# A change to a kernel

A Trainium2 kernel in raw Bass. Each change is traced through the code before it is run; then its result is given, and at the end why.

## The inputs

From the reference program:

~~~python
kernel_name = 'mk_conv_preact_d4_conv_nchw32_28bf94'
~~~

The reference program's inputs, by name, type and shape:

~~~text
x: float32 [16, 32, 128, 128]
L0_conv_A_a: float32 [128, 128]
L0_conv_A_m: float32 [128, 128]
L0_conv_beta: float32 [3]
L0_conv_W_add: float32 [128, 128]
L0_conv_W_mod: float32 [128, 128]
L0_conv_W1: float32 [128, 256]
L0_conv_b1: float32 [128]
L0_conv_w2: float32 [128]
L0_conv_b2: float32 [1]
L1_conv_offset_conv_w: float32 [18, 32, 3, 3]
L1_conv_offset_conv_b: float32 [18]
L1_conv_gn_offset_w: float32 [18]
L1_conv_gn_offset_b: float32 [18]
L1_conv_in_proj_w: float32 [36, 9]
L1_conv_conv1d_w: float32 [18, 4]
L1_conv_conv1d_b: float32 [18]
L1_conv_x_proj_w: float32 [33, 18]
L1_conv_dt_proj_w: float32 [18, 1]
L1_conv_dt_proj_b: float32 [18]
L1_conv_A_log: float32 [18, 16]
L1_conv_A_b_log: float32 [18, 16]
L1_conv_D_ssm: float32 [18]
L1_conv_out_proj_w: float32 [9, 18]
L1_conv_altho: float32 []
L1_conv_dsc_w: float32 [32, 32, 9, 1]
L1_conv_dsc_b: float32 [32]
L1_conv_gn_w: float32 [32]
L1_conv_gn_b: float32 [32]
L2_conv_weight: float32 [32, 32, 3, 3]
L2_conv_bias: float32 [32]
L3_conv_conv1_w: float32 [32, 160, 3, 3]
L3_conv_conv1_b: float32 [32]
L3_conv_conv2_w: float32 [32, 32, 3, 3]
L3_conv_conv2_b: float32 [32]
L3_conv_conv3_w: float32 [32, 32, 3, 3]
L3_conv_conv3_b: float32 [32]
L3_conv_conv4_w: float32 [32, 32, 3, 3]
L3_conv_conv4_b: float32 [32]
L3_conv_conv5_w: float32 [32, 32, 3, 3]
L3_conv_conv5_b: float32 [32]
L3_conv_conv6_w: float32 [32, 32, 3, 3]
L3_conv_conv6_b: float32 [32]
L3_conv_conv7_w: float32 [32, 32, 3, 3]
L3_conv_conv7_b: float32 [32]
L3_conv_deconv1_w: float32 [32, 32, 2, 2]
L3_conv_deconv1_b: float32 [32]
L3_conv_deconv2_w: float32 [32, 32, 2, 2]
L3_conv_deconv2_b: float32 [32]
L3_conv_deconv3_w: float32 [32, 32, 2, 2]
L3_conv_deconv3_b: float32 [32]
~~~

## The kernel

This version passes the check below. Parts that the changes do not touch are left out, as marked.

~~~python
from contextlib import ExitStack
import concourse.bass as bass
from concourse import mybir
F32 = mybir.dt.float32
BF16 = mybir.dt.bfloat16
ACT = mybir.ActivationFunctionType
ALU = mybir.AluOpType
AX = mybir.AxisListType
P = 128
T = 32
H = 128
W = 128
# ... lines 13 to 28 left out
def at(first, n=1):
    return bass.ds(first, n)
def norm_table(nc, stage, x, table, pair_mean, B):
    C = x.shape[1]
# ... lines 33 to 35 left out
    with ExitStack() as ctx:
# ... lines 37 to 42 left out
        sq = m.sb("sq", [P, B])
# ... lines 44 to 52 left out
        block = ctx.enter_context(nc.Block())
        @block.sync
        def _(sp):
            sp.dma_start(pm[:, :], pair_mean).then_inc(s_pm, 16)
            with sp.Fori(0, B // 2) as j:
                for u in range(2):
                    sp.wait_ge(s_free, j * 2 + u + 1)
                    sp.dma_start(xt[:, u, :], image[at(j * 2 + u), :, :].rearrange("b p n -> p (b n)")).then_inc(s_load[u], 16)
            sp.wait_ge(s_tab, 2)
            sp.dma_start(table.rearrange("b p s -> p b s"), out[:, :, :]).then_inc(s_out, 16)
            sp.wait_ge(s_out, 16)
# ... lines 64 to 94 left out
        def _(pe):
            pe.wait_ge(s_pm, 16)
            pe.wait_ge(s_mv, 1)
            pe.matmul(ps[:, 0:2 * B], pm[:, :], mv[:, :, :].rearrange("p b s -> p (b s)"), start=True, stop=True).then_inc(s_mm, 1)
        @block.scalar
        def _(act):
            act.wait_ge(s_v, 3)
            act.activation(dev[:, :], var[:, :], ACT.Sqrt, bias=eps[:, 0:1]).then_inc(s_sqrt, 1)
# ... lines 103 to 105 left out
def layer0(nc, x, table, step_table, own_term, ident, aaT, amT, beta, waT, wmT, wuT, wvT, b1, w2, b2, out, B):
    G = 4
# ... lines 108 to 110 left out
    R = 32
# ... lines 112 to 116 left out
    with ExitStack() as ctx:
# ... lines 118 to 138 left out
        gn = m.sb("gn", [P, 2, 2, 2])
# ... lines 140 to 157 left out
        ot = m.sb("ot", [P, 2, G, P])
# ... lines 159 to 163 left out
        stored = [m.sem("stored0"), m.sem("stored1")]
# ... lines 165 to 170 left out
        block = ctx.enter_context(nc.Block())
        @block.sync
        def _(sp):
# ... lines 174 to 182 left out
            def load(i, u):
                sp.dma_start(xs[:, u, :, :], xg[at(i)].rearrange("i c t d -> (i c) t d")).then_inc(x_in[u], 16)
                sp.dma_start(gn[:, u, :, :], tg[at(i), :, 0, :].broadcast_to([P, 2, 2])).then_inc(x_in[u], 16)
                sp.dma_start(stp[:, u, :], step_table[at(i), :].broadcast_to([P, 1 + G])).then_inc(x_in[u], 16)
            def store(i, u):
                sp.wait_ge(out_ready, i + 1)
                sp.dma_start(og[at(i)].rearrange("i c t d -> (i c) t d"), ot[:, u, :, :]).then_inc(stored[u], 16)
# ... lines 190 to 206 left out
        def _(v):
            v.memset(w2z[:, :], 0.0).then_inc(zeroed, 1)
            v.wait_ge(zeroed, 1)
# ... lines 210 to 215 left out
            v.tensor_reduce(bsm[:, 1:2], bex[:, :], AX.X, ALU.add).then_inc(beta_max, 1)
# ... lines 217 to 236 left out
        def _(g):
            g.memset(sums[:, G - 1, :], 0.0).then_inc(sum_done, G)
            for u in range(2):
                g.memset(ot[:, u, 0, 0:1], 0.0).then_inc(stored[u], 16)
            def step_sums(i, u, first, last):
                for r in range(first, last):
                    if maker[r] == "g":
# ... lines 244 to 246 left out
                        g.tensor_tensor(mx[:, r % QB, :, :, :], pv[:, u, :, :].unsqueeze(1).broadcast_to([P, 4, G, P]),
                                        rows.broadcast_to([P, 4, G, P]), ALU.add).then_inc(g_sums, 1)
            def running_mean(n, jn, un):
# ... lines 250 to 254 left out
                for t in range(G):
# ... lines 256 to 258 left out
                    g.tensor_tensor(sums[:, t, :], before, hT[:, un, t, :], ALU.add).then_inc(sum_done, 1)
# ... lines 260 to 269 left out
            def finish(i, u, pair):
                g.wait_ge(z_ready, i + 1)
                g.wait_ge(stored[u], pair * 16 + 16)
                g.tensor_tensor(ot[:, u, :, :], zs[:, :, :], xs[:, u, :, :], ALU.add).then_inc(out_ready, 1)
# ... lines 274 to 288 left out
        def _(act):
            act.wait_ge(beta_max, 1)
            act.activation(bex[:, :], bt[:, :], ACT.Exp, bias=bsm[:, 0:1]).then_inc(beta_exp, 1)
# ... lines 292 to 295 left out
            def normalise(n, jn, un):
                act.wait_ge(x_in[un], jn * 48 + 48)
                for k in range(2):
                    ins = act.activation(h[:, un, 2 * k:2 * k + 2, :], xs[:, un, 2 * k:2 * k + 2, :], ACT.Identity,
                                         scale=gn[:, un, k, 0:1], bias=gn[:, un, k, 1:2])
                ins.then_inc(h_ready, 1)
# ... lines 302 to 304 left out
            def copy_projections(n, jn, un):
# ... lines 306 to 308 left out
                act.activation(puN[:, un, :, :], p_t[:, :], ACT.Identity, scale=-1.0, bias=nb1[:, 0:1]).then_inc(pu_ready, 1)
            def copy_corrections(n, jn, un):
                act.wait_ge(cor_done, n + 1)
                act.activation(cb[:, un, :], p_m[:, 0:G], ACT.Identity, scale=own[:, 0:1], bias=b2c[:, 0:1]).then_inc(cb_ready, 1)
# ... lines 313 to 315 left out
            def sigmoids(i, u):
                act.wait_ge(cb_ready, i + 1)
                act.wait_ge(dot_done, i * R + (R + QB))
                for t in range(G):
                    ins = act.activation(sg[:, t, :], p_s[:, 512 * u + P * t:512 * u + P * (t + 1)], ACT.Sigmoid,
                                         bias=cb[:, u, t:t + 1])
# ... lines 322 to 335 left out
            def group(i, u, following, before):
                act.wait_ge(pu_ready, i + 1)
                for r in range(R):
# ... lines 339 to 348 left out
                    if maker[r] == "a":
                        act.wait_ge(dot_done, i * R + (r + 1))
                        for q in range(4):
                            for t in range(G):
                                ins = act.activation(mx[:, r % QB, q, t, :], pv[:, u, t, :], ACT.Relu,
                                                     bias=puP[:, u, t, R * q + r:R * q + r + 1])
# ... lines 355 to 429 left out
def conv_layer(nc, stage, x, table, weights, bias, out, B, residual):
    C, WP = T, W + 2
    keep = out.shape[1]
    QR = H // 4
    RR = 512 // W
    NS = QR // RR
    with ExitStack() as ctx:
        m = Memory(nc, ctx, stage)
        img = m.sb("img", [P, 2, H, WP])
        gn = m.sb("gn", [3 * C, 2, 2])
        wt = m.sb("wt", [P, 3, C])
        bc = m.sb("bc", [P, 1])
        res = m.sb("res", [P, 2, QR * W]) if residual else None
        ot = m.sb("ot", [P, 2, QR * W])
        acc = m.bank("acc", NS)
        w_in, zeroed, norm_done, conv_done, evac_done = (m.sem(n) for n in ("w_in", "zeroed", "norm_done", "conv_done", "evac_done"))
        img_in = [m.sem("img_in0"), m.sem("img_in1")]
        res_in = [m.sem("res_in0"), m.sem("res_in1")]
        stored = [m.sem("stored0"), m.sem("stored1")]
        block = ctx.enter_context(nc.Block())
        @block.sync
        def _(sp):
            sp.dma_start(wt[:, :, :], weights).then_inc(w_in, 16)
            for g in range(4):
                sp.dma_start(bc[C * g:C * (g + 1), :], bias.rearrange("(p a) -> p a", a=1)).then_inc(w_in, 16)
            sp.wait_ge(zeroed, 2)
            def load(b, u):
                for dy in range(3):
                    lo, hi = max(0, 1 - dy), min(H, H + 1 - dy)
                    part = slice(C * dy, C * (dy + 1))
                    sp.dma_start(img[part, u, lo:hi, 1:W + 1],
                                 x[at(b), :, lo + dy - 1:hi + dy - 1, :].rearrange("b c h w -> (b c) h w")).then_inc(img_in[u], 16)
                    sp.dma_start(gn[part, u, :], table.rearrange("b (c q) s -> b c q s", c=C)[at(b), :, 0, :].rearrange("b c s -> (b c) s")).then_inc(img_in[u], 16)
                if residual:
                    for q in range(4):
                        sp.dma_start(res[C * q:C * (q + 1), u, :],
                                     x[at(b), :, QR * q:QR * (q + 1), :].rearrange("b c h w -> (b c) (h w)")).then_inc(res_in[u], 16)
            def store(b, u):
                sp.wait_ge(evac_done, b * NS + 2 * NS)
                for q in range(4):
                    sp.dma_start(out[at(b), :, QR * q:QR * (q + 1), :].rearrange("b c h w -> (b c) (h w)"),
                                 ot[C * q:C * q + keep, u, :]).then_inc(stored[u], 16)
            load(0, 0)
            load(1, 1)
            with sp.Fori(0, B // 2 - 1) as j:
                for u in range(2):
                    store(j * 2 + u, u)
                    load(j * 2 + u + 2, u)
            for u in range(2):
                store(B - 2 + u, u)
            for u in range(2):
                sp.wait_ge(stored[u], (B // 2 + 1) * 64)
        @block.scalar
        def _(act):
            with act.Fori(0, B // 2) as j:
                for u in range(2):
                    act.wait_ge(img_in[u], j * 96 + 96)
                    def norm(part, rows):
                        v = img[part, u, rows, 1:W + 1]
                        return act.activation(v, v, ACT.Identity, scale=gn[part, u, 0:1], bias=gn[part, u, 1:2])
                    norm(slice(C, 2 * C), slice(0, 1))
                    norm(slice(2 * C, 3 * C), slice(0, 1))
                    norm(slice(0, 2 * C), slice(H - 1, H))
                    for k in range(NS):
                        ins = norm(slice(0, 3 * C), slice(max(1, k * H // NS), min(H - 1, (k + 1) * H // NS)))
                    ins.then_inc(norm_done, 1)
        @block.tensor
        def _(pe):
            pe.wait_ge(w_in, 80)
            with pe.Fori(0, B // 2) as j:
                for u in range(2):
                    pe.wait_ge(norm_done, j * 2 + u + 1)
                    for k in range(NS):
                        pe.wait_ge(evac_done, j * (2 * NS) + (u * NS + k + 1))
                        for dx in range(3):
                            for q in range(4):
                                r0 = QR * q + RR * k
                                ins = pe.matmul(acc[C * q:C * (q + 1), 512 * k:512 * (k + 1)], wt[:, dx, :],
                                                img[:, u, r0:r0 + RR, dx:dx + W], start=dx == 0, stop=dx == 2,
                                                tile_position=(0, C * q))
                        ins.then_inc(conv_done, 1)
        @block.vector
        def _(v):
            v.memset(img[:, 0, :, :], 0.0).then_inc(zeroed, 1)
            v.memset(img[:, 1, :, :], 0.0).then_inc(zeroed, 1)
            v.memset(ot[:, 0, 1:2], 0.0).then_inc(evac_done, NS)
            v.memset(ot[:, 0, 2:3], 0.0).then_inc(stored[0], 64)
            v.memset(ot[:, 1, 0:1], 0.0).then_inc(stored[1], 64)
            v.wait_ge(w_in, 80)
            with v.Fori(0, B // 2) as j:
                for u in range(2):
                    v.wait_ge(stored[u], j * 64 + 64)
                    if residual:
                        v.wait_ge(res_in[u], j * 64 + 64)
                    for k in range(NS):
                        v.wait_ge(conv_done, j * (2 * NS) + (u * NS + k + 1))
                        sl = slice(512 * k, 512 * (k + 1))
                        if residual:
                            ins = v.scalar_tensor_tensor(out=ot[:, u, sl], in0=acc[:, sl], scalar=bc[:, 0:1], in1=res[:, u, sl],
                                                         op0=ALU.add, op1=ALU.add)
                        else:
                            ins = v.tensor_scalar(ot[:, u, sl], acc[:, sl], bc[:, 0:1], None, ALU.add)
                        ins.then_inc(evac_done, 1)
K = 9
L = H * W
LC = 512
NC = L // LC
HALO = 3
def sequences(nc, off, table, gw, gb, seq, B):
    HB = B // 2
    R = HB * K
    SEG = 8
    n_seg = NC // SEG
    rows = SEG * LC // W
    offk = off.rearrange("b c h w -> b c (h w)")
    tb = table.rearrange("b (c q) s -> b c q s", c=off.shape[1])
    with ExitStack() as ctx:
# ... lines 547 to 554 left out
        t_in, zeroed, sc_mul, sc_ready, tanh_done, flip_done = (m.sem(n) for n in "t_in zeroed sc_mul sc_ready tanh_done flip_done".split())
        offset_in = [m.sem("offset_in0"), m.sem("offset_in1")]
        stored = [m.sem("stored0"), m.sem("stored1")]
        block = ctx.enter_context(nc.Block())
# ... lines 559 to 564 left out
        def _(sp):
            for b in range(HB):
                part = slice(K * b, K * (b + 1))
                for hf in range(2):
                    sp.dma_start(tab[part, hf, :], tb[hf * HB + b, 0:K, 0, :]).then_inc(t_in, 16)
                sp.dma_start(wb[part, 0:1], gw.rearrange("(p a) -> p a", a=1)[0:K]).then_inc(t_in, 16)
                sp.dma_start(wb[part, 1:2], gb.rearrange("(p a) -> p a", a=1)[0:K]).then_inc(t_in, 16)
            for n, (hf, g) in enumerate(steps):
                u = n % 2
                if n >= 2:
                    sp.wait_ge(tanh_done, n - 1)
                for b in range(HB):
                    sp.dma_start(shifts[K * b:K * (b + 1), u, :], offk[hf * HB + b, 0:K, g * SEG * LC:(g + 1) * SEG * LC]).then_inc(offset_in[u], 16)
        @block.scalar
        def _(act):
            act.wait_ge(zeroed, 1)
            for d in range(2):
                for hf in range(2):
                    act.dma_start(seq[(d * 2 + hf) * NC, :, 0:HALO], zero[:, :]).then_inc(stored[0], 16)
            act.wait_ge(sc_ready, 2)
            for n, (hf, g) in enumerate(steps):
                u = n % 2
                act.wait_ge(offset_in[u], 16 * HB * (n // 2 + 1))
                if n >= 2:
                    act.wait_ge(stored[u], 64 * (n // 2) + (64 if u == 0 else 0))
                src = shifts[:, u, :].rearrange("p (h pair w) -> p h w pair", pair=2, w=W)
                dst = fwd[:, u, :].rearrange("p (h w pair) -> p h w pair", pair=2, w=W)
                act.activation(dst, src, ACT.Tanh, scale=sc[:, hf, 0:1], bias=sc[:, hf, 1:2]).then_inc(tanh_done, 1)
                act.wait_ge(flip_done, n + 1)
                c = g * SEG
                for d, tile, first in ((0, fwd, c), (1, bwd, NC - c - SEG)):
                    t = tile[:, u, :].rearrange("p (c n) -> p c n", n=LC)
                    act.dma_start(seq_at(d, hf, first, SEG)[:, :, HALO:], t).then_inc(stored[u], 16)
                    k = min(SEG, NC - 1 - first)
                    act.dma_start(seq_at(d, hf, first + 1, k)[:, :, 0:HALO], t[:, 0:k, LC - HALO:]).then_inc(stored[u], 16)
            for u in range(2):
                act.wait_ge(stored[u], 64 * (len(steps) // 2) + (64 if u == 0 else 0))
        @block.vector
        def _(v):
            v.memset(zero[:, :], 0.0).then_inc(zeroed, 1)
            v.wait_ge(t_in, 64 * HB)
            for hf in range(2):
                v.tensor_tensor(sc[:, hf, 0:1], tab[:, hf, 0:1], wb[:, 0:1], ALU.mult)
                v.scalar_tensor_tensor(out=sc[:, hf, 1:2], in0=tab[:, hf, 1:2], scalar=wb[:, 0:1], in1=wb[:, 1:2],
                                       op0=ALU.mult, op1=ALU.add).then_inc(sc_ready, 1)
            for n, (hf, g) in enumerate(steps):
                u = n % 2
                v.wait_ge(tanh_done, n + 1)
                if n >= 2:
                    v.wait_ge(stored[u], 64 * (n // 2) + (64 if u == 0 else 0))
                v.tensor_copy(bwd[:, u, :], fwd[:, u, ::-1]).then_inc(flip_done, 1)
# ... lines 616 to 628 left out
TILE_ROWS = 96
TAP_PARTS = ((0, 0, 0, 72), (0, 72, 0, 24), (1, 0, 24, 48), (1, 48, 0, 48), (2, 0, 48, 24), (2, 24, 0, 72))
def state_space(nc, seq, w_x, w_z, conv_rows, conv_b, w_dt, dt_rows, dt_b, w_b, w_c, a_log, keeps, d_skip, w_out,
                sel, sel_t, mixed, B):
    HB = B // 2
    R = HB * K
# ... lines 635 to 640 left out
    with ExitStack() as ctx:
# ... lines 642 to 655 left out
        sq = m.sb("sq", [TILE_ROWS, 2, 3, LC])
# ... lines 657 to 674 left out
        py = m.bank("py")
# ... lines 676 to 683 left out
        stored = [m.sem("stored0"), m.sem("stored1")]
        LOADS = 16 * len(TAP_PARTS)
        WEIGHTS = 13
        block = ctx.enter_context(nc.Block())
# ... lines 688 to 696 left out
        def _(sp):
# ... lines 698 to 702 left out
            def load(i, u):
                taps = (0, 1, 1, 2, 2, 3)
                rows = seq[at(i)].rearrange("i p n -> (i p) n")
                for tap, (tile, to, first, n) in zip(taps, TAP_PARTS):
                    sp.dma_start(sq[to:to + n, u, tile, :], rows[first:first + n, tap:tap + LC]).then_inc(s_in[u], 16)
            def load_rates(i, u):
                sp.dma_start(al[:, u, 0:D_IN], a_log[at(i)].rearrange("i p n -> (i p) n")).then_inc(a_in[u], 16)
                sp.dma_start(al[:, u, KEEP:], keeps[at(i), :].broadcast_to([NB, 1])).then_inc(a_in[u], 16)
            def store(i, u, use):
                sp.wait_ge(pp_drained, use + 1)
                sp.dma_start(mixed[at(i)].rearrange("i p n -> (i p) n"), osb[:, u, :]).then_inc(stored[u], 16)
# ... lines 714 to 731 left out
        def _(pe):
# ... lines 733 to 740 left out
            def z_proj(n, un, hf):
                into_pp(n, (Z0, Z1)[hf])
                pe.matmul(pp[:, :], wz[:, hf, :], sq[:, un, 2, :], start=True, stop=True).then_inc(pp_full, 1)
# ... lines 744 to 869 left out
        def _(act):
# ... lines 871 to 913 left out
            def decays(i, u, p):
# ... lines 915 to 918 left out
                for part in range(2):
                    act.activation(da[:, p % 3, part, :], pr[:, LC * part:LC * (part + 1)], ACT.Exp,
                                   scale=an[:, u, 2 * p + part:2 * p + part + 1]).then_inc(exp_done, 1)
# ... lines 922 to 1053 left out
def tap_rows(nc, seq, mixed, cum, ident, altho, rows_out, B):
    HB = B // 2
    R = HB * K
# ... lines 1057 to 1085 left out
        block = ctx.enter_context(nc.Block())
        steps = [(hf, g) for hf in range(2) for g in range(NSEG)]
        @block.sync
        def _(sp):
            sp.wait_ge(padded, 5)
            sp.dma_start(cm[0:R, :], cum).then_inc(w_load, 16)
            sp.dma_start(idn[:, :], ident[:, 0:R]).then_inc(w_load, 16)
            sp.dma_start(alt[:, :], altho.rearrange("(a n) -> a n", a=1).broadcast_to([P, 1])).then_inc(w_load, 16)
            for n, (hf, g) in enumerate(steps):
                u = n % 2
                if n >= 2:
                    sp.wait_ge(mm_done, n - 1)
                c = g * SEG
                fwd, bwd = hf * NC, (2 + hf) * NC
                view = lambda tile: tile[0:R, u, :].rearrange("p (c n) -> p c n", n=LC)
                sp.dma_start(view(f), seq[fwd + c:fwd + c + SEG, :, HALO:].rearrange("c p n -> p c n")).then_inc(s_in[u], 16)
                sp.dma_start(view(of), mixed[fwd + c + 1:fwd + c + 1 + SEG].rearrange("c p n -> p c n")).then_inc(s_in[u], 16)
                last = bwd + NC - c - SEG + 1
                sp.dma_start(view(ob), mixed[last:last + SEG].rearrange("c p n -> p c n")).then_inc(s_in[u], 16)
        @block.gpsimd
        def _(g):
            g.iota(base[:], pattern=[[2, SH // 2], [0, W], [1, 2]], base=0, channel_multiplier=0,
                   allow_small_or_imprecise_dtypes=True).then_inc(based, 1)
            for n, (hf, s) in enumerate(steps):
                u = n % 2
                here = slice(SH * s, SH * (s + 1))
                g.wait_ge(hi_ready, n + 1)
                g.wait_ge(y_ready, n + 1)
                if n >= 1:
                    g.wait_ge(r2_ready, n)
                g.tensor_tensor(r1[:], y[:, u], piece[:, 0, :, here], ALU.subtract).then_inc(r1_ready, 1)
                g.wait_ge(r1_ready, n + 1)
                g.wait_ge(mid_ready, n + 1)
                if n >= 1:
                    g.wait_ge(lo_ready, n)
                g.tensor_tensor(r2[:], r1[:], piece[:, 1, :, here], ALU.subtract).then_inc(r2_ready, 1)
# ... lines 1122 to 1150 left out
        def _(pe):
            pe.wait_ge(w_load, 48)
            pe.wait_ge(padded, 5)
            pe.wait_ge(wi_ready, 1)
            for n, (hf, g) in enumerate(steps):
                u = n % 2
                pe.wait_ge(s_in[u], 48 * (n // 2 + 1))
                if n >= 2:
                    pe.wait_ge(v1_ready, n - 1)
                backwards = ob[:, u, ::-1]
                for c in range(SEG):
                    out = acc[0:R, LC * (SEG * u + c):LC * (SEG * u + c + 1)]
                    sl = slice(LC * c, LC * (c + 1))
                    pe.matmul(out, cm[:, :], f[:, u, sl], start=True, stop=False)
                    pe.matmul(out, wi[:, :], of[:, u, sl], start=False, stop=False)
                    ins = pe.matmul(out, wi[:, :], backwards[:, sl], start=False, stop=True)
                ins.then_inc(mm_done, 1)
# ... lines 1168 to 1195 left out
def deform(nc, x, table, rows, row_weights, taps, dsc_b, gw, gb, ident, mean_all, out, B):
# ... lines 1197 to 1199 left out
    C = T
# ... lines 1201 to 1204 left out
    GN = C // 4
# ... lines 1206 to 1237 left out
    with ExitStack() as ctx:
# ... lines 1239 to 1247 left out
        bias = m_.sb("bias", [P, 2])
# ... lines 1249 to 1261 left out
        res = m_.sb("res", [P, 2, C, W])
        xr = m_.sb("xr", [P, C, W])
        parts = m_.sb("parts", [P, GN, 6])
        sq = m_.sb("sq", [P, GN, 2])
# ... lines 1266 to 1276 left out
        to = m_.sb("to", [P, C])
        pt = m_.bank("pt", 4)
        pg = m_.bank("pg", 2)
        po = m_.bank("po", 2)
# ... lines 1281 to 1289 left out
        block = ctx.enter_context(nc.Block())
        n_zero, n_w = 4, 18
# ... lines 1292 to 1352 left out
        def _(pe):
# ... lines 1354 to 1409 left out
            pe.wait_ge(zeroed, n_zero)
            pe.wait_ge(rw_ready, 1)
            pe.wait_ge(wsum4_ready, 4)
            pe.matmul(po[:, 0:B], wsum4[0:C, :, :].rearrange("p a c -> p (a c)"), st[0:C, :, 1], start=True, stop=True, tile_position=(0, 0)).then_inc(bias_ps, 1)
# ... lines 1414 to 1439 left out
        def _(v):
            for tile, value in ((rwf, 0.0), (yt, 1.0), (eps, EPS), (xr, 0.0)):
                v.memset(tile[:], value).then_inc(zeroed, 1)
            v.wait_ge(w_load, 16 * n_w)
            v.wait_ge(zeroed, n_zero)
            v.tensor_copy(rw[:, :], rwf[:, :]).then_inc(rw_ready, 1)
            v.tensor_reduce(wsum[:, :], wt[:, :].rearrange("p (k o) -> p o k", k=K), AX.X, ALU.add).then_inc(wsum_ready, 1)
# ... lines 1447 to 1449 left out
            def weights(b, u):
                v.tensor_scalar(wz[:, u, :], wt[:, :], st[:, at(b), 0], -1.0, ALU.mult, ALU.mult).then_inc(wz_ready, 1)
                v.tensor_copy(bias[:, u:u + 1], biases[:, at(b)]).then_inc(wz_ready, 1)
# ... lines 1453 to 1459 left out
            def place(b, u, s):
# ... lines 1461 to 1464 left out
                v.tensor_copy(res[:, u, :, s::S].rearrange("p o g -> p g o"), po[:, at_:at_ + P].rearrange("p (g o) -> p g o", g=4)).then_inc(res_part, 1)
# ... lines 1466 to 1479 left out
            def moments(b):
                v.wait_ge(bn_done, b + 1)
                v.tensor_tensor(mv[:, 0, :], parts[:, :, 1], parts[:, :, 4], ALU.add).then_inc(mv_ready, 1)
                v.tensor_tensor(mv[:, 2, :], parts[:, :, 2], parts[:, :, 5], ALU.add).then_inc(mv_ready, 1)
                v.tensor_tensor(sq[:, :, :], pick(1), pick(1), ALU.mult).then_inc(sq_ready, 1)
            def square_moment(b):
                v.wait_ge(sq_ready, b + 1)
                v.tensor_tensor(mv[:, 1, :], sq[:, :, 0], sq[:, :, 1], ALU.add).then_inc(mv_ready, 1)
# ... lines 1488 to 1494 left out
            def squares(b):
# ... lines 1496 to 1498 left out
                v.scalar_tensor_tensor(out=square_mean[:, :], in0=gm[:, 2, :], scalar=1.0 / 512, in1=half[:, :], op0=ALU.mult, op1=ALU.add).then_inc(square_mean_ready, 1)
# ... lines 1500 to 1553 left out
        def _(act):
# ... lines 1555 to 1561 left out
            def copy_po(b, u, s):
# ... lines 1563 to 1567 left out
                act.activation(osb[:, s % 2, :], po[:, 512 * (s % 2):512 * (s % 2) + P], ACT.Identity, bias=bias[:, u:u + 1]).then_inc(po_copied, 1)
# ... lines 1569 to 1573 left out
            def deviation(b):
                act.wait_ge(var_ready, b + 1)
                act.activation(dev[:, :], var[:, :], ACT.Sqrt, bias=eps[:, 0:1]).then_inc(dev_ready, 1)
            def scaled(b, u, o):
                if o == 0:
                    act.wait_ge(to_ready, b + 1)
                act.activation(res[:, u, o, :], res[:, u, o, :], ACT.Identity, scale=so[:, o:o + 1], bias=to[:, o:o + 1]).then_inc(normed, 1)
            act.wait_ge(w_load, 16 * n_w)
            act.wait_ge(zeroed, n_zero)
            act.wait_ge(bias_ps, 1)
            act.activation(biases[:, :], po[:, 0:B], ACT.Identity, bias=bcol[:, 0:1]).then_inc(bias_ready, 1)
# ... lines 1585 to 1610 left out
        def _(g):
            def load_x(b, o):
                part = slice(HC * o, HC * (o + 1))
                g.dma_start(xr[:, part, :], x[at(b), part].rearrange("b c h w -> (b h) c w")).then_inc(xr_in, 16)
            def store(b, u, o):
                part = slice(HC * o, HC * (o + 1))
                g.dma_start(out[at(b), part].rearrange("b c h w -> (b h) c w"), res[:, u, part, :]).then_inc(stored, 16)
            def image(b, u, first, last):
                shares = C // SHARE
                for n in range(shares):
# ... lines 1621 to 1626 left out
                    g.tensor_tensor(res[:, u, part, :], res[:, u, part, :], xr[:, part, :], ALU.add).then_inc(fin_ready, 1)
# ... lines 1628 to 1636 left out
            g.wait_ge(zeroed, n_zero)
# ... lines 1638 to 1641 left out
def edges(nc, x, table, w_four, w_fifth, mean_four, mean_fifth, c_four, c_fifth, bias, out, B):
    C, WP = T, W + 2
    RB = 16
    NB = H // RB
    RC = 512 // W
    NCH = H // RC
    QR = H // 4
    NS = QR // RC
    with ExitStack() as ctx:
# ... lines 1651 to 1658 left out
        gn = m.sb("gn", [3 * C, B, 2])
        gcur = m.sb("gcur", [3 * C, 2])
        xb = m.sb("xb", [3 * C, 2, RB, W])
        xn = m.sb("xn", [P, 2, RB, WP])
        r4 = m.sb("r4", [P, H + 2, WP])
        r5 = m.sb("r5", [P, H, WP])
# ... lines 1665 to 1667 left out
        sq = m.sb("sq", [P, 2])
# ... lines 1669 to 1674 left out
        pooled = m.sb("pooled", [P, NS, RC // 2 * W // 2])
        po = m.sb("po", [P, NS, RC // 2 * W // 2])
# ... lines 1677 to 1680 left out
        names = ("zeroed w_load xn_int xn_ready x_used op_done copy4 copy5 stat_done stat4_done g_ready ag_done sq_ready mv_ready sum_done gm_ready ms_ready "
                 "var_ready dev_ready rstd_ready sc_ready norm4 norm5 conv_done pool_done biased stored")
        (zeroed, w_load, xn_int, xn_ready, x_used, op_done, copy4, copy5, stat_done, stat4_done, g_ready, ag_done, sq_ready, mv_ready, sum_done, gm_ready, ms_ready,
         var_ready, dev_ready, rstd_ready, sc_ready, norm4, norm5, conv_done, pool_done, biased, stored) = (m.sem(n) for n in names.split())
        x_in = [m.sem("x_in0"), m.sem("x_in1")]
        block = ctx.enter_context(nc.Block())
        n_zero = 11
        X_DMAS = 4
        @block.sync
        def _(sp):
            sp.wait_ge(zeroed, n_zero)
# ... lines 1692 to 1695 left out
            for g in range(4):
                sp.dma_start(bc[C * g:C * (g + 1), :], bias.rearrange("(p a) -> p a", a=1)).then_inc(w_load, 16)
            for g in range(3):
                sp.dma_start(gn[C * g:C * (g + 1), :, :], tb[:, :, 0, :]).then_inc(w_load, 16)
            with sp.Fori(0, B) as b:
                for k in range(NB):
                    u = k % 2
                    sp.wait_ge(x_used, b * NB + (k + 1))
                    for dy in range(3):
                        part = slice(C * dy, C * (dy + 1))
                        lo, hi = RB * k + dy - 1, RB * (k + 1) + dy - 1
                        first, last = max(lo, 0), min(hi, H)
                        row = lambda a, e: x[at(b), :, a:e, :].rearrange("b c h w -> (b c) h w")
# ... lines 1709 to 1711 left out
                        if hi > H:
                            sp.dma_start(xb[part, u, RB - 1:RB, :], row(H - 2, H - 1)).then_inc(x_in[u], 16)
                sp.wait_ge(biased, b + 1)
                for g in range(4):
                    sp.dma_start(out[at(b), :, QR // 2 * g:QR // 2 * (g + 1), :].rearrange("b c h w -> (b c) (h w)"),
                                 po[C * g:C * (g + 1)].rearrange("p s n -> p (s n)")).then_inc(stored, 16)
# ... lines 1718 to 1723 left out
        def _(act):
            act.wait_ge(w_load, 16 * 13)
            act.wait_ge(zeroed, n_zero)
            with act.Fori(0, B) as b:
                def normalise(k):
                    u = k % 2
                    act.wait_ge(x_in[u], arrived(b, k))
                    act.wait_ge(op_done, b * NCH + (k * RB // RC + 1))
                    act.activation(xn[0:3 * C, u, :, 1:W + 1], xb[:, u], ACT.Identity, scale=gcur[:, 0:1], bias=gcur[:, 1:2]).then_inc(x_used, 1)
                    act.wait_ge(x_used, b * NB + (k + 3))
                    act.activation(xn[0:3 * C, u, :, 0:1], xn[0:3 * C, u, :, 2:3], ACT.Copy)
                    act.activation(xn[0:3 * C, u, :, W + 1:W + 2], xn[0:3 * C, u, :, W - 1:W], ACT.Copy).then_inc(xn_ready, 1)
                act.wait_ge(g_ready, b + 1)
                normalise(0)
                for ch in range(NCH):
                    k = ch * RC // RB
                    if ch % (RB // RC) == 1 and k + 1 < NB:
                        normalise(k + 1)
                    act.wait_ge(op_done, b * NCH + (ch + 1 + 2 * RB // RC))
                    if ch == 0:
                        act.wait_ge(conv_done, b * NS + NS)
                    act.activation(r4[:, 1 + RC * ch:1 + RC * (ch + 1), 1:W + 1],
                                   p4[:, 512 * (ch % 2):512 * (ch % 2 + 1)].rearrange("p (y x) -> p y x", x=W), ACT.Copy)
                    act.activation(r5[C:2 * C, RC * ch:RC * (ch + 1), 1:W + 1],
                                   p5[C:2 * C, 512 * (ch % 2):512 * (ch % 2 + 1)].rearrange("p (y x) -> p y x", x=W), ACT.Copy).then_inc(copy4, 1)
                act.wait_ge(var_ready, b + 1)
                act.activation(dev[:, :], var[:, :], ACT.Sqrt).then_inc(dev_ready, 1)
                act.wait_ge(sc_ready, b + 1)
                act.wait_ge(copy5, b * NCH + (NCH + 2))
                act.wait_ge(copy4, b * NCH + (NCH + 2))
                def norm5_rows(part, rows):
                    v = r5[part, rows, 1:W + 1]
                    return act.activation(v, v, ACT.Identity, scale=sc[part, 1, 0:1], bias=sc[part, 1, 1:2])
                norm5_rows(slice(C, 2 * C), slice(0, 1))
                norm5_rows(slice(2 * C, 3 * C), slice(0, 1))
                norm5_rows(slice(0, 2 * C), slice(H - 1, H))
                norm5_rows(slice(0, 3 * C), slice(1, H - 1)).then_inc(norm5, 1)
        @block.vector
        def _(v):
            for tile in (w4, w5, m4, m5, c4, c5, xn, r4, r5, ag, var):
                v.memset(tile[:], 0.0).then_inc(zeroed, 1)
            for n, (sem, free) in enumerate(((x_used, 2), (op_done, 2 * RB // RC), (conv_done, NS), (copy4, 2), (copy5, 2), (stat_done, 2),
                                             (pool_done, 3), (stored, 64))):
                v.memset(po[:, 0, n:n + 1], 0.0).then_inc(sem, free)
            v.wait_ge(w_load, 16 * 13)
            with v.Fori(0, B) as b:
                v.tensor_scalar(gcur[:, :], gn[:, at(b), :].rearrange("p b s -> p (b s)"), 1.0, None, ALU.mult).then_inc(g_ready, 1)
                for ch in range(NCH):
                    v.wait_ge(op_done, b * NCH + (ch + 1 + 2 * RB // RC))
                    if ch == 0:
                        v.wait_ge(conv_done, b * NS + NS)
                    bank = slice(512 * (ch % 2), 512 * (ch % 2 + 1))
                    lo, hi = RC * ch, RC * (ch + 1)
                    cut = 1 if hi == H else 0
                    src = lambda part: p5[part, bank].rearrange("p (y x) -> p y x", x=W)
                    v.tensor_copy(r5[0:C, lo + 1:hi + 1 - cut, 1:W + 1], src(slice(0, C))[:, 0:RC - cut, :])
                    cut = 1 if lo == 0 else 0
                    v.tensor_copy(r5[2 * C:3 * C, lo - 1 + cut:hi - 1, 1:W + 1], src(slice(2 * C, 3 * C))[:, cut:RC, :]).then_inc(copy5, 1)
                    v.bn_stats(parts5[0:C, ch, :], p5[0:C, bank]).then_inc(stat_done, 1)
# ... lines 1783 to 1790 left out
                v.tensor_tensor(sq[:, :], ag[:, :, 0], ag[:, :, 0], ALU.mult).then_inc(sq_ready, 1)
                v.tensor_copy(mv[:, :, 0], ag[:, :, 0])
                v.wait_ge(sq_ready, b + 1)
                v.tensor_tensor(mv[:, :, 1], ag[:, :, 1], sq[:, :], ALU.add).then_inc(mv_ready, 1)
# ... lines 1795 to 1803 left out
                v.wait_ge(dev_ready, b + 1)
                v.reciprocal(sc[:, 0, 0:1], dev[:, 0:1])
                v.reciprocal(sc[0:3 * C, 1, 0:1], dev[0:3 * C, 1:2]).then_inc(rstd_ready, 1)
                v.wait_ge(rstd_ready, b + 1)
                v.scalar_tensor_tensor(out=sc[:, 0, 1:2], in0=gm[:, 0, 0:1], scalar=-1.0, in1=sc[:, 0, 0:1], op0=ALU.mult, op1=ALU.mult)
                v.scalar_tensor_tensor(out=sc[0:3 * C, 1, 1:2], in0=gm[0:3 * C, 1, 0:1], scalar=-1.0, in1=sc[0:3 * C, 1, 0:1],
                                       op0=ALU.mult, op1=ALU.mult).then_inc(sc_ready, 1)
                v.wait_ge(sc_ready, b + 1)
                v.wait_ge(copy4, b * NCH + (NCH + 2))
                inner = r4[:, 1:H + 1, 1:W + 1]
                v.tensor_scalar(inner, inner, sc[:, 0, 0:1], sc[:, 0, 1:2], ALU.mult, ALU.add).then_inc(norm4, 1)
                for k in range(NS):
                    v.wait_ge(conv_done, b * NS + (NS + k + 1))
                    v.tensor_reduce(pooled[:, k, :].rearrange("p (a w) -> p a w", w=W // 2),
                                    pc[:, 512 * (k % 3):512 * (k % 3 + 1)].rearrange("p (a dy x dx) -> p a x dy dx", a=RC // 2, dy=2, dx=2),
                                    AX.XY, ALU.max).then_inc(pool_done, 1)
                v.wait_ge(pool_done, b * NS + (NS + 3))
                v.wait_ge(stored, b * 64 + 64)
                v.tensor_scalar(po[:, :, :], pooled[:, :, :], bc[:, 0:1], None, ALU.add).then_inc(biased, 1)
        @block.tensor
        def _(pe):
            pe.wait_ge(w_load, 16 * 13)
            pe.wait_ge(zeroed, n_zero)
            with pe.Fori(0, B) as b:
                for ch in range(NCH):
                    k, r = ch * RC // RB, ch * RC % RB
                    if r == 0:
                        pe.wait_ge(xn_ready, b * NB + (k + 1))
                    pe.wait_ge(copy4, b * NCH + (ch + 1))
                    pe.wait_ge(stat_done, b * NCH + (ch + 1))
                    for w, acc, n in ((w4, p4, P), (w5, p5, 3 * C)):
                        for dx in range(3):
                            ins = pe.matmul(acc[0:n, 512 * (ch % 2):512 * (ch % 2 + 1)], w[:, dx, :], xn[:, k % 2, r:r + RC, dx:dx + W],
                                            start=dx == 0, stop=dx == 2)
                    ins.then_inc(op_done, 1)
                pe.wait_ge(mv_ready, b + 1)
                pe.matmul(ps[:, 0:2], m4[:, :], mv[:, 0, :], start=True, stop=True)
                pe.matmul(ps[0:3 * C, 2:4], m5[:, :], mv[:, 1, :], start=True, stop=True).then_inc(sum_done, 1)
                pe.wait_ge(norm4, b + 1)
                pe.wait_ge(norm5, b + 1)
                for k in range(NS):
                    pe.wait_ge(pool_done, b * NS + (k + 1))
                    taps = [(c4[:, 3 * dy + dx, :], r4, dy, dx) for dy in range(3) for dx in range(3)]
                    taps += [(c5[:, dx, :], r5, 0, dx) for dx in range(3)]
                    for n, (w, src, dy, dx) in enumerate(taps):
                        for g in range(4):
                            r0 = QR * g + RC * k + dy
                            ins = pe.matmul(pc[C * g:C * (g + 1), 512 * (k % 3):512 * (k % 3 + 1)], w, src[:, r0:r0 + RC, dx:dx + W],
                                            start=n == 0, stop=n == len(taps) - 1, tile_position=(0, C * g))
                    ins.then_inc(conv_done, 1)
def hourglass(nc, x, table, first, w_convs, w_deconvs, biases, out, B):
    IM = P // T
    NG = B // IM
    RO = 8
    NT = H // RO
    XB = 4
    BANKS = 4
    S1, S2, S3 = H // 2, H // 4, H // 8
    phases = (("conv2", S1 * S1 // 512, "v"), ("conv3", S2 * S2 // 512, "v"), ("conv4", 2, "a"), ("deconv1", 2, "a"),
              ("conv5", S2 * S2 // 512, "a"), ("deconv2", 4 * S3 * S3 * 4 // 512, "a"),
              ("conv6", S1 * S1 // 512, "a"), ("deconv3", 4 * S1 * S1 // 512, "a"), ("conv7", H * W // 512, "v"))
# ... lines 1865 to 1876 left out
    with ExitStack() as ctx:
# ... lines 1878 to 1880 left out
        bias = m.sb("bias", [P, 9])
        gn = m.sb("gn", [P, NG, 2])
# ... lines 1883 to 1888 left out
        in7 = m.sb("in7", [P, H + 2, W + 2])
# ... lines 1890 to 1896 left out
        names = "w_load zeroed in2_load product_done act_took dve_took in3_ready in4_ready gcur_ready h_ready out_ready"
        (w_load, zeroed, in2_load, product_done, act_took, dve_took, in3_ready, in4_ready, gcur_ready, h_ready,
         out_ready) = (m.sem(n) for n in names.split())
        x_in = [m.sem(f"x_in{u}") for u in range(XB)]
        stored = [m.sem(f"stored{u}") for u in range(XB)]
        block = ctx.enter_context(nc.Block())
# ... lines 1903 to 1905 left out
        def _(sp):
            for dst, src in ((wc[:], w_convs), (wd[:], w_deconvs), (bias[:], biases)):
                sp.dma_start(dst, src).then_inc(w_load, 16)
            tb = table.rearrange("(g b) (c q) s -> b c g q s", b=IM, q=4)
            for b in range(IM):
                sp.dma_start(gn[T * b:T * (b + 1), :, :], tb[b, :, :, 0, :]).then_inc(w_load, 16)
            sp.wait_ge(zeroed, 6)
            with sp.Fori(0, NG) as g:
                sp.wait_ge(product_done, chunk_no(g, "conv3"))
                sp.dma_start(in2[:, 1:S1 + 1, 1:S1 + 1], fg[at(g), :, :].rearrange("g p (h w) -> (g p) h w", w=S1)).then_inc(in2_load, 16)
                with sp.Fori(0, NT // XB) as j:
                    for u in range(XB):
                        sp.wait_ge(out_ready, g * NT + j * XB + (u + 3))
                        sp.dma_start(og[at(g), :, at(RO * W * (j * XB + u), RO * W)].rearrange("g p n -> (g p) n"),
                                     xt[:, u].rearrange("p y x -> p (y x)")).then_inc(stored[u], 16)
            for u in range(XB):
                sp.wait_ge(stored[u], 16 * (NG * NT // XB + 1))
        @block.gpsimd
        def _(pool):
            with pool.Fori(0, NG) as g:
                with pool.Fori(0, NT // XB) as j:
                    for u in range(XB):
                        pool.wait_ge(stored[u], (g * (NT // XB) + j) * 16 + 16)
                        pool.dma_start(xt[:, u].rearrange("p y x -> p (y x)"),
                                       xg[at(g), :, at(RO * W * (j * XB + u), RO * W)].rearrange("g p n -> (g p) n")).then_inc(x_in[u], 16)
        @block.tensor
        def _(pe):
            pe.wait_ge(w_load, 16 * (3 + IM))
            pe.wait_ge(zeroed, 6)
# ... lines 1935 to 1940 left out
            def convolve(g, name, k, src, size, rows, i, u):
                bank_free(g, name, i, u)
                for tap in range(9):
                    ins = pe.matmul(bank(name, u, rows * size), wc[:, k, tap, :],
                                    src[:, at((i + u) * rows + tap // 3, rows), tap % 3:tap % 3 + size], start=tap == 0, stop=tap == 8)
                ins.then_inc(product_done, 1)
            def spread(g, name, k, src, rows, j, tap):
                bank_free(g, name, j * 4, tap)
                pe.matmul(bank(name, tap), wd[:, k, tap, :], src[:, at(j * rows, rows), :], start=True, stop=True).then_inc(product_done, 1)
            with pe.Fori(0, NG) as g:
                with pe.Fori(0, S1 // 8 // BANKS) as j:
# ... lines 1952 to 1990 left out
        def _(act):
            act.wait_ge(w_load, 16 * (3 + IM))
            act.wait_ge(zeroed, 6)
            def add_bias(g, name, i, u, dst, src, column):
                act.wait_ge(product_done, chunk_no(g, name, i) + (u + 1 + PRIMED))
                act.activation(dst, src, ACT.Identity, bias=bias[:, column:column + 1]).then_inc(act_took, 1)
            def places(tile, size):
                return tile[:, 1:size + 1, 1:size + 1].rearrange("p (h a) (w b) -> p a b h w", a=2, b=2)
            with act.Fori(0, NG) as g:
# ... lines 2000 to 2028 left out
                with act.Fori(0, NT // XB) as j:
                    for u in range(XB):
                        act.wait_ge(x_in[u], (g * (NT // XB) + j) * 16 + 16)
                        act.wait_ge(out_ready, g * NT + j * XB + (u + 1))
                        act.activation(ht[:, u % 2], xt[:, u], ACT.Identity, scale=gcur[:, 0:1], bias=gcur[:, 1:2]).then_inc(h_ready, 1)
        @block.vector
        def _(v):
            for i, (sem, n) in enumerate([(product_done, PRIMED), (act_took, BANKS), (dve_took, BANKS), (out_ready, 2)] + [(s, 16) for s in stored]):
                v.memset(most[:, 0, i:i + 1], 0.0).then_inc(sem, n)
            for tile in (in2, in3, in4, in5, in6, in7):
                v.memset(tile[:], 0.0).then_inc(zeroed, 1)
            v.wait_ge(w_load, 16 * (3 + IM))
            v.wait_ge(zeroed, 6)
# ... lines 2042 to 2045 left out
            with v.Fori(0, NG) as g:
                v.wait_ge(out_ready, g * NT + 2)
                v.tensor_scalar(gcur[:, :], gn[:, at(g), :].rearrange("p g s -> p (g s)"), 1.0, None, ALU.mult).then_inc(gcur_ready, 1)
# ... lines 2049 to 2051 left out
                v.tensor_scalar(in3[:, 1:S2 + 1, 1:S2 + 1], most[:, :, :], bias[:, 0:1], None, ALU.add).then_inc(in3_ready, 1)
# ... lines 2053 to 2058 left out
                v.tensor_scalar(in4[:, 1:S3 + 1, 1:S3 + 1], half.rearrange("p (h w) -> p h w", w=S3), bias[:, 1:2], None, ALU.add).then_inc(in4_ready, 1)
                with v.Fori(0, NT // XB) as j:
                    v.wait_ge(in4_ready, g + 1)
                    for u in range(XB):
                        v.wait_ge(h_ready, g * NT + j * XB + (u + 1))
                        rows = 512 // W
                        for c in range(RO // rows):
# ... lines 2066 to 2068 left out
                            v.scalar_tensor_tensor(out=part, in0=product("conv7", chunk), scalar=bias[:, 5:6], in1=part,
                                                   op0=ALU.add, op1=ALU.mult).then_inc(dve_took, 1)
                        v.wait_ge(dve_took, taken_before(g, "conv7", "v", j * 2 * XB) + (2 * u + 2 + BANKS))
                        v.tensor_tensor(xt[:, u], xt[:, u], ht[:, u % 2], ALU.add).then_inc(out_ready, 1)
def program(nc, a, out):
    B = a["x"].shape[0]
# ... lines 2075 to 2085 left out
    rows = scratch("rows", [3, B * K, L], BF16)
# ... lines 2087 to 2122 left out
    rows = np.zeros((D_IN, 2), np.int64)
    for c in range(D_IN):
        half, quadrant, run = place(c)
        rows[c] = half, 32 * quadrant + n * run
# ... lines 2127 to 2181 left out
    C, f = T, np.float32
# ... lines 2183 to 2212 left out
    B, G, L0, L1 = I["x"].shape[0], 4, "L0_conv_", "L1_conv_"
# ... lines 2214 to 2252 left out
~~~

## The check

Each version is built for the chip and then run in the instruction-level simulator with its race detector on. The run must end, and the outputs must be finite and agree with the reference within bounds. A version can fail by a data race, a semaphore race, a deadlock, NaN or inf, wrong values, a read of memory that it has not written, or a refusal by the build. The simulator fills memory that was never written with NaN and refuses most reads of bytes that still belong to an earlier tile.

## Change 1, to the kernel above

~~~diff
--- before.py
+++ after.py
@@ -1762,6 +1762,8 @@
         def _(v):
             for tile in (w4, w5, m4, m5, c4, c5, xn, r4, r5, ag, var):
                 v.memset(tile[:], 0.0).then_inc(zeroed, 1)
+            v.wait_ge(zeroed, n_zero)
+            v.scalar_tensor_tensor(out=xn[:, 0, 0:4, 0:128], in0=xn[:, 1, 0:4, 0:128], scalar=0.6, in1=xn[:, 1, 4:8, 1:129], op0=ALU.mult, op1=ALU.add, accum_out=sq[:, 0:1]).then_inc(pool_done, 1)
             for n, (sem, free) in enumerate(((x_used, 2), (op_done, 2 * RB // RC), (conv_done, NS), (copy4, 2), (copy5, 2), (stat_done, 2),
                                              (pool_done, 3), (stored, 64))):
                 v.memset(po[:, 0, n:n + 1], 0.0).then_inc(sem, free)
@@ -1820,6 +1822,10 @@
                 v.wait_ge(pool_done, b * NS + (NS + 3))
                 v.wait_ge(stored, b * 64 + 64)
                 v.tensor_scalar(po[:, :, :], pooled[:, :, :], bc[:, 0:1], None, ALU.add).then_inc(biased, 1)
+        @block.gpsimd
+        def _(g):
+            g.wait_ge(zeroed, n_zero)
+            g.tensor_tensor(po[:, 0, 0:4], po[:, 0, 4:8], po[:, 1, 4:8], ALU.add)
         @block.tensor
         def _(pe):
             pe.wait_ge(w_load, 16 * 13)
~~~

### Trace

1. The diff, in order.
   - `edges`, vector: a new `v.wait_ge(zeroed, n_zero)`.
   - Vector: a new `scalar_tensor_tensor` reads `xn[:, 1, ...]`, writes `xn[:, 0, 0:4, 0:128]`, sends an accumulator to `sq[:, 0:1]` and increments `pool_done` by 1. It sits before the priming memsets.
   - A new gpsimd stream waits for `zeroed` and runs one `tensor_tensor` over `po`, reading `po[:, 0, 4:8]` and `po[:, 1, 4:8]` and writing `po[:, 0, 0:4]`. It has no increment.

2. Can the new wait hang? The loop `for tile in (w4, w5, m4, m5, c4, c5, xn, r4, r5, ag, var)` has 11 tiles, each with `.then_inc(zeroed, 1)`, and `n_zero = 11`. The value reaches 11 before any further vector work is needed, so the wait closes.

3. Are the operands of `scalar_tensor_tensor` legal and written? `xn` is `[P, 2, RB, WP]` = [128, 2, 16, 130]. Rows 0:4 by columns 0:128, rows 4:8 by 1:129: each is 4 x 128 and within bounds. All inputs were zeroed and waited for. Both SBUF inputs start at partition 0, so the differing-quadrant rule of the Trainium skill on VectorE is not involved. The result is 0.6 * 0 + 0 = 0. `sq[:, 0:1]` is rewritten by `v.tensor_tensor(sq[:, :], ...)` before use.

4. Does the write to `xn` collide with ScalarE? `normalise(0)` waits `op_done >= 1`, and that priming comes from a memset issued after the new instruction on the vector queue. The Trainium skill calls that queue strict FIFO. The values stay zero, and the halo columns are rewritten by ScalarE. No firm failure arises here.

5. What does the extra `pool_done` increment do? Priming was `(pool_done, 3)` for the three banks of `pc`; now the starting value is 1 + 3 = 4. NS = QR // RC = 32 // 4 = 8. At b = 0, PE waits `pool_done >= k + 1`:
   - k = 0, 1, 2 need 1, 2, 3 and use banks 0, 1, 2.
   - k = 3 needs 4 and uses bank 0 again. Formerly that took the reduce of k = 0; now 4 is there already.
   - k = 7 needs 8, which is four reduces done (k = 0..3), while bank 1 was last filled at k = 4, whose reduce is not required.

6. So is `pc` bank 0 safe? At k = 3 PE writes columns 0:512 while the vector engine may still run `v.tensor_reduce(... pc[:, 512 * (k % 3) ...])` for k = 0. Nothing orders the two. That is a PSUM race, but it lies late in the first image, after all the norm work.

7. Another reader of that count: `v.wait_ge(pool_done, b * NS + (NS + 3))` needs 11 at b = 0. From 4, seven reduces meet it, so the wait no longer covers the reduce of k = 7, whose `pooled[:, 7, :]` the next `tensor_scalar` reads. The VectorE page of the Trainium skill warns that a same-engine read-after-write without a semaphore can be stale. This is a second ordering hole, later still.

8. The gpsimd operation: is it legal? `po` is `m.sb`, thus SBUF rather than PSUM, with shape [128, 8, 128] (RC // 2 * W // 2 = 128). Slices of 4 columns match. It is a permitted engine and memory.

9. Who writes `po` before that read? The printed writers are the memsets `v.memset(po[:, 0, n:n + 1], 0.0)` for n = 0..7 and `v.tensor_scalar(po[:, :, :], ...)` at the end of each image. `zeroed` counts neither, and `po` is not in the tuple of 11. At `zeroed = 11` the gpsimd instruction is released, while the vector engine first runs the new 512-element operation and only then the eight memsets.

10. What does gpsimd read, then? `po[:, 0, 4:8]` gets its memsets at n = 4..7, not ordered with the read. `po[:, 1, 4:8]` is written by no memset at all; its first writer is the `tensor_scalar` after 8 reduces. The read therefore finds bytes that `po` has never held: NaN filling, or what an earlier stage's tile left at that address.

11. The same instruction also conflicts with the memsets: it writes columns 0..3, which memsets n = 0..3 write, and reads 4..7, which memsets n = 4..7 write. No semaphore orders these accesses of the two engines, so this is a race as well. Its second party comes after the new vector operation, whereas the gpsimd read may start at once.

12. Forecast by order. The unwritten read of `po[:, 1, 4:8]` holds on any realistic schedule and is reached as soon as `zeroed` is 11. The race with the memsets follows shortly, and the PSUM bank overwrite at k = 3 much later. A failure is expected, most likely as the unwritten read; the data race on `po` is the close alternative.

Verdict before the run: it reads memory that it has not written, or goes out of bounds (chance of passing: 3 in 100).

### Result

The version read memory that it had not written, or went out of bounds.

~~~text
RuntimeError: Attempt to read data for sbuf tensor l3a_po (id: 228) accessed memory that's potentially conflicting with
  - l2_ot (line 23, 
~~~

## Trying a fix

Steps 9 and 10 found it: `l3a_po` (id 228) is the `po` read, and the bytes still belong to `l2_ot`; the message is cut after "line 23, ". The repair zeroes `po` before `zeroed` completes, and also closes the races of step 11 and the count of steps 5 to 7.

~~~diff
--- before.py
+++ after.py
@@ -1685,5 +1685,5 @@
         x_in = [m.sem("x_in0"), m.sem("x_in1")]
         block = ctx.enter_context(nc.Block())
-        n_zero = 11
+        n_zero = 12
         X_DMAS = 4
         @block.sync
@@ -1761,11 +1761,11 @@
         @block.vector
         def _(v):
-            for tile in (w4, w5, m4, m5, c4, c5, xn, r4, r5, ag, var):
+            for tile in (w4, w5, m4, m5, c4, c5, xn, r4, r5, ag, var, po):
                 v.memset(tile[:], 0.0).then_inc(zeroed, 1)
             v.wait_ge(zeroed, n_zero)
             v.scalar_tensor_tensor(out=xn[:, 0, 0:4, 0:128], in0=xn[:, 1, 0:4, 0:128], scalar=0.6, in1=xn[:, 1, 4:8, 1:129], op0=ALU.mult, op1=ALU.add, accum_out=sq[:, 0:1]).then_inc(pool_done, 1)
             for n, (sem, free) in enumerate(((x_used, 2), (op_done, 2 * RB // RC), (conv_done, NS), (copy4, 2), (copy5, 2), (stat_done, 2),
-                                             (pool_done, 3), (stored, 64))):
-                v.memset(po[:, 0, n:n + 1], 0.0).then_inc(sem, free)
+                                             (pool_done, 2))):
+                v.memset(pooled[:, 0, n:n + 1], 0.0).then_inc(sem, free)
             v.wait_ge(w_load, 16 * 13)
             with v.Fori(0, B) as b:
@@ -1826,5 +1826,5 @@
         def _(g):
             g.wait_ge(zeroed, n_zero)
-            g.tensor_tensor(po[:, 0, 0:4], po[:, 0, 4:8], po[:, 1, 4:8], ALU.add)
+            g.tensor_tensor(po[:, 0, 0:4], po[:, 0, 4:8], po[:, 1, 4:8], ALU.add).then_inc(stored, 64)
         @block.tensor
         def _(pe):
~~~

With twelve zeroings counted, gpsimd reads only zeros. The priming memsets move to `pooled`, which only the vector stream uses. The 64 of `stored` now come from gpsimd, so `tensor_scalar` on `po` follows it, and totals stay equal. `pool_done` starts at 1 + 2 = 3 again. The remaining risks are a left-out line that counts `zeroed` literally, and how the accumulator output of the new vector operation is treated. Chance of passing: 84 in 100.

The patched version passed the check.

The run confirms the patch as a whole on the simulator; the patched version was not run on a chip. It cures the fault: `po` is zeroed and counted before gpsimd reads it, and both added operations stay. The moved priming, `stored` and `pool_done` hunks were not tested alone. Given up: every stream that waits for `zeroed` now waits for a twelfth memset. A separate memset and semaphore for `po` would spare them that.

## Why change 1 failed

The deciding rule comes from the check's text: most reads of bytes that still belong to an earlier tile are refused. A wait covers only the writes that its semaphore counts and whatever is ordered before them. Before the change no gpsimd stream in the printed `edges` touched `po`, and the vector stream wrote it before `sp` stored it.

On a chip the read would return stale bytes. The unordered write to `po[:, 0, 0:4]` is overwritten by the `tensor_scalar` in a likely order, so output harm from this read is not settled (not run).

The trace in hindsight. The forecast was right. Step 9 decided it, by listing the writers of `po` against what `zeroed` counts; step 10 drew the read of `po[:, 1, 4:8]` from that. The message settles step 10's choice between "NaN filling, or what an earlier stage's tile left": it was an earlier tile.

The recount of steps 5 and 7 holds: 1 + 3 = 4, so k = 3 needs no reduce, and 11 needs seven. The failing run stopped before showing that fault, or the race of step 11. The patched version has neither: `pool_done` starts at 1 + 2 = 3, the priming memsets write `pooled`, and gpsimd's increment of `stored` orders it before the `tensor_scalar`.

Step 4 ended on "No firm failure arises here", which rests on queue order. The patched version keeps that write to `xn` and passes.

To carry over. When a change adds an engine stream that reads a tile after a shared "zeroed" wait, check that every slice read has a write under that name that is ordered before the read, either because the wait's semaphore counts that write or because another order covers it.
